# Shared expert: its first part's weights are loaded and split during routing, with weight buffers that outlive both stages

A Trainium2 kernel in raw Bass, reviewed for correctness before it was run.

## The reference

~~~python
import numpy as np
import jax
import jax.numpy as jnp
def _softmax(x, axis=-1):
    return jax.nn.softmax(x, axis=axis)
def _gelu(x):
    return jax.nn.gelu(x, approximate=True)
def _silu(x):
    return jax.nn.silu(x)
def _sigmoid(x):
    return jax.nn.sigmoid(x)
def _layernorm(x, axis=-1, eps=1e-05):
    m = jnp.mean(x, axis=axis, keepdims=True)
    v = jnp.var(x, axis=axis, keepdims=True)
    return (x - m) / jnp.sqrt(v + eps)
def _scatter_add(tgt, idx, src, axis=0):
    return tgt.at[idx].add(src)
def _segment_sum(src, seg, n):
    return jax.ops.segment_sum(src, seg, n)
kernel_name = 'mk_seq_postln_d1_jaxref_r8_0f6d5a'
def setup_inputs(seed: int=0):
    np.random.seed(seed)
    _w = jnp.asarray
    def _L0_attn_setup():
        import jax, jax.numpy as jnp
        import numpy as np
        import math
        DIM = 512
        N_HEADS = 32
        N_KV_HEADS = 8
        HEAD_DIM = DIM // N_HEADS
        N_REP = N_HEADS // N_KV_HEADS
        ROPE_BASE = 10000.0
        def apply_rotary_emb(x):
            b, s, h, d = x.shape
            inv_freq = 1.0 / ROPE_BASE ** (jnp.arange(0, d, 2, dtype=jnp.float32) / d)
            pos = jnp.arange(s, dtype=jnp.float32)
            ang = pos[:, None] * inv_freq[None, :]
            cos = jnp.cos(ang)[None, :, None, :]
            sin = jnp.sin(ang)[None, :, None, :]
            xr = x.reshape(b, s, h, d // 2, 2)
            x0, x1 = (xr[..., 0], xr[..., 1])
            out = jnp.stack([x0 * cos - x1 * sin, x0 * sin + x1 * cos], axis=-1)
            return out.reshape(b, s, h, d)
        key = jax.random.key(seed)
        ks = jax.random.split(key, 5)
        sc = 1.0 / math.sqrt(DIM)
        return {'x': jax.random.normal(ks[0], (2, 256, DIM), dtype=jnp.float32), 'Wq': jax.random.normal(ks[1], (DIM, N_HEADS * HEAD_DIM), dtype=jnp.float32) * sc, 'Wk': jax.random.normal(ks[2], (DIM, N_KV_HEADS * HEAD_DIM), dtype=jnp.float32) * sc, 'Wv': jax.random.normal(ks[3], (DIM, N_KV_HEADS * HEAD_DIM), dtype=jnp.float32) * sc, 'Wo': jax.random.normal(ks[4], (N_HEADS * HEAD_DIM, DIM), dtype=jnp.float32) * sc}
    _L0_attn_in = _L0_attn_setup()
    def _L0_ffn_setup():
        import jax, jax.numpy as jnp
        import numpy as np
        HIDDEN = 512
        MOE_INTER = 128
        SHARED_INTER = 512
        NUM_EXPERTS = 16
        TOP_K = 2
        def _moe_forward(x, gate_w, w_gate_up, w_down, shared_w_gate_up, shared_w_down):
            orig_shape = x.shape
            x2 = x.reshape(-1, orig_shape[-1])
            gu_s = x2 @ shared_w_gate_up.T
            g_s, u_s = jnp.split(gu_s, 2, axis=-1)
            shared_out = jax.nn.silu(g_s) * u_s @ shared_w_down.T
            logits = x2 @ gate_w.T
            probs = jax.nn.softmax(logits, axis=-1)
            topk_vals, topk_idx = jax.lax.top_k(probs, TOP_K)
            topk_vals = topk_vals / jnp.sum(topk_vals, axis=-1, keepdims=True)
            combine = jnp.sum(jax.nn.one_hot(topk_idx, NUM_EXPERTS, dtype=x2.dtype) * topk_vals[..., None], axis=1)
            gu = jnp.einsum('th,eih->eti', x2, w_gate_up)
            g, u = jnp.split(gu, 2, axis=-1)
            act = jax.nn.silu(g) * u
            out_e = jnp.einsum('eti,ehi->eth', act, w_down)
            moe_out = jnp.einsum('eth,te->th', out_e, combine)
            return (moe_out + shared_out).reshape(orig_shape)
        key = jax.random.key(seed)
        ks = jax.random.split(key, 6)
        s = 0.02
        hidden_states = jax.random.normal(ks[0], (2, 256, HIDDEN), dtype=jnp.float32)
        gate_w = jax.random.normal(ks[1], (NUM_EXPERTS, HIDDEN), dtype=jnp.float32) * s
        w_gate_up = jax.random.normal(ks[2], (NUM_EXPERTS, 2 * MOE_INTER, HIDDEN), dtype=jnp.float32) * s
        w_down = jax.random.normal(ks[3], (NUM_EXPERTS, HIDDEN, MOE_INTER), dtype=jnp.float32) * s
        shared_w_gate_up = jax.random.normal(ks[4], (2 * SHARED_INTER, HIDDEN), dtype=jnp.float32) * s
        shared_w_down = jax.random.normal(ks[5], (HIDDEN, SHARED_INTER), dtype=jnp.float32) * s
        return {'hidden_states': hidden_states, 'gate_w': gate_w, 'w_gate_up': w_gate_up, 'w_down': w_down, 'shared_w_gate_up': shared_w_gate_up, 'shared_w_down': shared_w_down}
    _L0_ffn_in = _L0_ffn_setup()
    _d = {'L0_attn_x': _L0_attn_in['x'], 'L0_attn_Wq': _L0_attn_in['Wq'], 'L0_attn_Wk': _L0_attn_in['Wk'], 'L0_attn_Wv': _L0_attn_in['Wv'], 'L0_attn_Wo': _L0_attn_in['Wo'], 'L0_ffn_gate_w': _L0_ffn_in['gate_w'], 'L0_ffn_w_gate_up': _L0_ffn_in['w_gate_up'], 'L0_ffn_w_down': _L0_ffn_in['w_down'], 'L0_ffn_shared_w_gate_up': _L0_ffn_in['shared_w_gate_up'], 'L0_ffn_shared_w_down': _L0_ffn_in['shared_w_down']}
    _x0 = _d['L0_attn_x']
    _d['L0_attn_x'] = jax.random.normal(jax.random.fold_in(jax.random.key(seed), 1), (2, 1024, 512), dtype=_x0.dtype)
    del _x0
    return _d
def reference(L0_attn_x, L0_attn_Wq, L0_attn_Wk, L0_attn_Wv, L0_attn_Wo, L0_ffn_gate_w, L0_ffn_w_gate_up, L0_ffn_w_down, L0_ffn_shared_w_gate_up, L0_ffn_shared_w_down):
    def _L0_attn_ref(x, Wq, Wk, Wv, Wo):
        import jax, jax.numpy as jnp
        import numpy as np
        import math
        DIM = 512
        N_HEADS = 32
        N_KV_HEADS = 8
        HEAD_DIM = DIM // N_HEADS
        N_REP = N_HEADS // N_KV_HEADS
        ROPE_BASE = 10000.0
        def apply_rotary_emb(x):
            b, s, h, d = x.shape
            inv_freq = 1.0 / ROPE_BASE ** (jnp.arange(0, d, 2, dtype=jnp.float32) / d)
            pos = jnp.arange(s, dtype=jnp.float32)
            ang = pos[:, None] * inv_freq[None, :]
            cos = jnp.cos(ang)[None, :, None, :]
            sin = jnp.sin(ang)[None, :, None, :]
            xr = x.reshape(b, s, h, d // 2, 2)
            x0, x1 = (xr[..., 0], xr[..., 1])
            out = jnp.stack([x0 * cos - x1 * sin, x0 * sin + x1 * cos], axis=-1)
            return out.reshape(b, s, h, d)
        b, s, _ = x.shape
        xq = (x @ Wq).reshape(b, s, N_HEADS, HEAD_DIM)
        xk = (x @ Wk).reshape(b, s, N_KV_HEADS, HEAD_DIM)
        xv = (x @ Wv).reshape(b, s, N_KV_HEADS, HEAD_DIM)
        xq = apply_rotary_emb(xq)
        xk = apply_rotary_emb(xk)
        xk = jnp.repeat(xk, N_REP, axis=2)
        xv = jnp.repeat(xv, N_REP, axis=2)
        scores = jnp.einsum('bqhd,bkhd->bhqk', xq, xk) / math.sqrt(HEAD_DIM)
        causal = jnp.tril(jnp.ones((s, s), dtype=bool))
        scores = jnp.where(causal[None, None], scores, -jnp.inf)
        probs = jax.nn.softmax(scores.astype(jnp.float32), axis=-1).astype(xq.dtype)
        out = jnp.einsum('bhqk,bkhd->bqhd', probs, xv).reshape(b, s, N_HEADS * HEAD_DIM)
        return out @ Wo
    def _L0_ffn_ref(hidden_states, gate_w, w_gate_up, w_down, shared_w_gate_up, shared_w_down):
        import jax, jax.numpy as jnp
        import numpy as np
        HIDDEN = 512
        MOE_INTER = 128
        SHARED_INTER = 512
        NUM_EXPERTS = 16
        TOP_K = 2
        def _moe_forward(x, gate_w, w_gate_up, w_down, shared_w_gate_up, shared_w_down):
            orig_shape = x.shape
            x2 = x.reshape(-1, orig_shape[-1])
            gu_s = x2 @ shared_w_gate_up.T
            g_s, u_s = jnp.split(gu_s, 2, axis=-1)
            shared_out = jax.nn.silu(g_s) * u_s @ shared_w_down.T
            logits = x2 @ gate_w.T
            probs = jax.nn.softmax(logits, axis=-1)
            topk_vals, topk_idx = jax.lax.top_k(probs, TOP_K)
            topk_vals = topk_vals / jnp.sum(topk_vals, axis=-1, keepdims=True)
            combine = jnp.sum(jax.nn.one_hot(topk_idx, NUM_EXPERTS, dtype=x2.dtype) * topk_vals[..., None], axis=1)
            gu = jnp.einsum('th,eih->eti', x2, w_gate_up)
            g, u = jnp.split(gu, 2, axis=-1)
            act = jax.nn.silu(g) * u
            out_e = jnp.einsum('eti,ehi->eth', act, w_down)
            moe_out = jnp.einsum('eth,te->th', out_e, combine)
            return (moe_out + shared_out).reshape(orig_shape)
        return _moe_forward(hidden_states, gate_w, w_gate_up, w_down, shared_w_gate_up, shared_w_down)
    x = L0_attn_x
    x = _layernorm(x + _L0_attn_ref(x, L0_attn_Wq, L0_attn_Wk, L0_attn_Wv, L0_attn_Wo), axis=-1)
    x = _layernorm(x + _L0_ffn_ref(x, L0_ffn_gate_w, L0_ffn_w_gate_up, L0_ffn_w_down, L0_ffn_shared_w_gate_up, L0_ffn_shared_w_down), axis=-1)
    return x
_drawn_inputs = setup_inputs
def setup_inputs(seed=0):
    import zlib
    import numpy as np
    out = dict(_drawn_inputs(seed))
    spreads = {}
    factors = {'L0_ffn_gate_w': 3.447, 'L0_ffn_w_gate_up': 3.226, 'L0_ffn_w_down': 3.227}
    for name, (base, spread) in spreads.items():
        noise = np.random.default_rng([zlib.crc32(name.encode()), seed]).standard_normal(out[name].shape)
        drawn = base * np.exp(spread * noise) if base else spread * noise
        out[name] = jnp.asarray(drawn.astype(out[name].dtype))
    for name, factor in factors.items():
        out[name] = (out[name] * factor).astype(out[name].dtype)
    return out
~~~

## The kernel before

This version passed the check below.

Parts that the change does not touch are left out, as marked.

~~~python
from contextlib import ExitStack
import concourse.bass as bass
from concourse import mybir
F32 = mybir.dt.float32
F32R = mybir.dt.float32r
BF16 = mybir.dt.bfloat16
I32 = mybir.dt.int32
ALU = mybir.AluOpType
ACT = mybir.ActivationFunctionType
AX = mybir.AxisListType
P = 128
BATCH, SEQ, DIM = 2, 1024, 512
TOKENS = BATCH * SEQ
HEADS, KV_HEADS, HEAD = 32, 8, 16
REP = HEADS // KV_HEADS
PAIRS = HEAD // 2
KC = DIM // P
CHUNK = 512
CHUNKS = TOKENS // CHUNK
KT = SEQ // P
GROUPS = BATCH * KV_HEADS
SETS = HEADS * PAIRS // P
SET_HEADS = P // PAIRS
COLS = 7
SCALE = HEAD ** -0.5
VW = 32
EXPERTS, INTER = 16, 128
SHARED = 512 // INTER
SLOT_TILES = 2 * TOKENS // P + EXPERTS
SAFE_NORM = 160.0
BOUND_ROW = 4 * HEAD + 2
LARGEST = 3.4028234663852886e38
DMA = 16
# ... lines 34 to 36 left out
def project_qkv(nc, x_t, w_qkv, cos, sin, ident_dram, q_s, k_s, m_s, values, ident, bound, loose):
    with ExitStack() as c:
        sb = lambda n, s, d=F32: c.enter_context(nc.sbuf_tensor(n, s, d))
        sem = lambda n: c.enter_context(nc.semaphore(n))
# ... lines 41 to 62 left out
        acc = [c.enter_context(nc.psum_tensor(f"acc{j}", [P, CHUNK], F32)) for j in range(COLS)]
        small = c.enter_context(nc.psum_tensor("small", [P, CHUNK], F32))
# ... lines 65 to 75 left out
        N_SETS = SETS + 1
        W_PARTS = [(2 * P * s, min(2 * P * (s + 1), COLS * P)) for s in range(N_SETS + 1)]
# ... lines 78 to 224 left out
        def _(pe):
# ... lines 226 to 228 left out
            with pe.Fori(0, CHUNKS) as n:
# ... lines 230 to 240 left out
                for j in range(COLS):
                    if j < 2 * N_SETS:
                        if j % 2 == 0:
                            pe.wait_ge(products, n * N_SETS + j // 2 + 1)
                            pe.wait_ge(w_split, j // 2 + 1)
                    else:
                        pe.wait_ge(v_copied, n + 1)
                        pe.wait_ge(w_split, len(W_PARTS))
                    terms = [(k, a, b) for k in range(KC) for a, b in ((w_hi, xh), (w_hi, xl), (w_lo, xh))]
                    for i, (k, a, b) in enumerate(terms):
# ... lines 251 to 267 left out
def exact_maxima(nc, q_s, k_s, m_s, ident, bound, loose):
    with ExitStack() as c:
        sb = lambda n, s, d=F32: c.enter_context(nc.sbuf_tensor(f"em_{n}", s, d))
        sem = lambda n: c.enter_context(nc.semaphore(f"em_{n}"))
# ... lines 272 to 275 left out
        score_ps = c.enter_context(nc.psum_tensor("em_score_ps", [P, SEQ], F32))
        turn_ps = c.enter_context(nc.psum_tensor("em_turn_ps", [KT, P], F32))
# ... lines 278 to 286 left out
        def _(sp):
            def body():
                with sp.Fori(0, GROUPS) as g:
                    b, kv = g // KV_HEADS, g % KV_HEADS
                    cols = bass.ds(b * SEQ, SEQ)
                    for r in range(REP):
# ... lines 293 to 300 left out
                        for copy in range(2):
                            sp.dma_start(q_st[2 * HEAD * copy:2 * HEAD * (copy + 1), :].bitcast(F32),
                                         q_s[bass.ds(kv * REP + r, 1), :, :, cols].rearrange("h a d t -> (h a d) t")
                                         ).then_inc(q_in, DMA)
                        sp.wait_ge(split, h + 1)
                        for part, src in enumerate((m_hi, m_lo)):
                            sp.dma_start(m_s[bass.ds(kv * REP + r, 1), part, cols].rearrange("h (t p) -> (h t) p", p=P),
# ... lines 308 to 318 left out
        def _(dve):
            def body():
# ... lines 321 to 323 left out
                with dve.Fori(0, GROUPS) as g:
                    for r in range(REP):
# ... lines 326 to 333 left out
                        dve.wait_ge(topped, (h + 1) * KT + 1)
                        nc.vector.tensor_scalar(minus[:], top[:], -1.0, None, ALU.mult).then_inc(negated, 1)
                        dve.wait_ge(stored, h * (2 * DMA) + 1)
                        dve.wait_ge(turned, h + 1)
                        nc.vector.tensor_copy(m_hi[:], turn_ps[:]).then_inc(high, 1)
                        dve.wait_ge(high, h + 1)
                        nc.vector.tensor_tensor(m_lo[:], turn_ps[:], m_hi[:], ALU.subtract).then_inc(split, 1)
                dve.wait_ge(cleared, 1)
            where_loose(dve, body)
# ... lines 343 to 361 left out
def attend(nc, q_s, k_s, m_s, values, bound, o_s, d_s):
    with ExitStack() as c:
        sb = lambda n, s, d=F32: c.enter_context(nc.sbuf_tensor(n, s, d))
        sem = lambda n: c.enter_context(nc.semaphore(n))
        ROWS = 4 * HEAD + 3
        SLOTS = 4
# ... lines 368 to 373 left out
        ring = [c.enter_context(nc.psum_tensor(f"ring{j}", [P, SEQ], F32)) for j in range(3)]
        out_ps = c.enter_context(nc.psum_tensor("out_ps", [P, SEQ], F32))
        loaded = [sem("loaded0"), sem("loaded1")]
        LOADS, STORES = 7, 2 * REP
# ... lines 378 to 381 left out
        UNIT = []
# ... lines 383 to 386 left out
        UNITS = len(UNIT)
        LAST = [max(u for u in range(UNITS) if UNIT[u][0] == kt) for kt in range(KT)]
        AHEAD = 6
        HALF = [(0, CHUNK), (CHUNK, SEQ)]
        SLOT = [u % 3 for u in range(UNITS - 1)] + [1]
        LAST_IN_SLOT = [max(v for v in range(-UNITS, u) if SLOT[v % UNITS] == SLOT[u]) for u in range(UNITS)]
# ... lines 393 to 400 left out
        WEIGH_AT = [6, 8, 10, 12, 14, 16, 17, 18, 20, 24, 26, 27]
# ... lines 402 to 405 left out
        def _(sp):
            def load(parity, b, kv, first=False):
                q, k, st = q_st[parity], k_st[parity], loaded[parity]
                head = kv * REP
                cols = bass.ds(b * SEQ, SEQ)
                for r in range(2):
                    sp.dma_start(q[32 * r:32 * r + 32, :, :].bitcast(F32),
                                 q_s[bass.ds(head, REP), :, :, cols].rearrange("h a d t -> (a d) h t")).then_inc(st, DMA)
                    for s in range(2):
                        at = 32 * r + HEAD * s
# ... lines 416 to 419 left out
                sp.dma_start(q[4 * HEAD:ROWS - 1, :, :].bitcast(F32),
                             m_s[bass.ds(head, REP), :, cols].rearrange("h a t -> a h t")).then_inc(st, DMA)
            load(0, 0, 0, first=True)
            load(1, 0, 1, first=True)
# ... lines 424 to 440 left out
            for parity in range(2):
                sp.wait_ge(loaded[parity], (GROUPS // 2 + 1) * LOADS * DMA)
                sp.wait_ge(out_stored[parity], GROUPS // 2 * STORES * DMA + 1)
        @block.scalar
# ... lines 445 to 460 left out
        def _(pool):
            def stage_v(parity, b, kv):
                nc.gpsimd.tensor_copy(v_st[parity][:, :, 0:HEAD],
                                      values[:, bass.ds(b * KT, KT), bass.ds(kv * HEAD, HEAD)]).then_inc(v_staged, 1)
            for p in range(2):
                nc.gpsimd.memset(k_st[p][4 * HEAD:P, :].bitcast(F32), 0.0).then_inc(blank, 1)
# ... lines 467 to 519 left out
        def _(pe):
# ... lines 521 to 544 left out
            pe.wait_ge(bounded, 2)
            pe.wait_ge(loaded[0], LOADS * DMA)
            for u in range(AHEAD):
                if u >= 3:
                    pe.wait_ge(expd, u - 2)
                score(0, u)
            with pe.Fori(0, GROUPS // 2) as i:
                for parity in range(2):
                    g = i * 2 + parity
                    for u in range(AHEAD, UNITS + AHEAD):
                        nxt, v = divmod(u, UNITS)
                        pe.wait_ge(expd, (g + nxt) * UNITS + LAST_IN_SLOT[v] + 1)
                        if u == UNITS:
                            pe.wait_ge(loaded[1 - parity], (i + 1 + parity) * (LOADS * DMA))
                        score(parity ^ nxt, v)
                        for kt, half in weigh_after[u]:
                            weigh(parity, g, kt, half)
def project_out(nc, x, w_o, w_gate, ident, o_s, d_s, r_s, x_s, rows, t_hi, t_lo, logits):
    with ExitStack() as c:
        sb = lambda n, s, d=F32: c.enter_context(nc.sbuf_tensor(f"po_{n}", s, d))
        sem = lambda n: c.enter_context(nc.semaphore(f"po_{n}"))
        ps = lambda n: c.enter_context(nc.psum_tensor(f"po_{n}", [P, CHUNK], F32))
        TILES = CHUNK // P
# ... lines 568 to 598 left out
        def _(sp):
            prime(sp, a_split, by=2 * KC)
            prime(sp, added, by=TILES + 1)
            sp.dma_start(den[:], d_s.rearrange("h (a b) -> (h a) b", b=den.shape[1])).then_inc(den_in, DMA)
            def load_sums(n):
                sp.dma_start(o_c[n % 2][:], o_s.rearrange("(c h) d t -> (h d) c t", c=KC)[:, :, n * CHUNK:(n + 1) * CHUNK]
# ... lines 605 to 607 left out
            sp.wait_ge(inverted, 1)
            sp.dma_start(r_s.rearrange("h (a b) -> (h a) b", b=den.shape[1]), den[:]).then_inc(inv_out, DMA)
            load_sums(1)
            sp.dma_start(wg[:], w_gate.rearrange("(c p) n -> p c n", p=P)).then_inc(wg_in, DMA)
# ... lines 612 to 626 left out
            for n in range(CHUNKS):
                sp.wait_ge(rows_kept, (n + 1) * TILES + TILES)
                sp.dma_start(x_s[n * CHUNK:(n + 1) * CHUNK, :].rearrange("(t p) d -> p t d", p=P),
                             rows[:, n * TILES:(n + 1) * TILES, :]).then_inc(rows_out, DMA)
            sp.wait_ge(rows_out, CHUNKS * DMA)
        @block.gpsimd
        def _(pool):
            with pool.Fori(0, CHUNKS // 2) as i:
                for p in range(2):
# ... lines 636 to 639 left out
                    for k in range(KC):
# ... lines 641 to 643 left out
                        pool.wait_ge(divided, n * KC + k + 1)
                        nc.gpsimd.tensor_tensor(a_lo[p][:, k, :], o_c[p][:, k, :], a_hi[p][:, k, :], ALU.subtract).then_inc(a_split, 1)
        @block.scalar
        def _(act):
            prime(act, rows_kept, by=TILES)
            act.wait_ge(wo_in, DMA)
            nc.scalar.activation(wo_hi[:], wo[:], ACT.Copy).then_inc(w_high, 1)
            act.wait_ge(wg_in, DMA)
            nc.scalar.activation(wg_hi[:], wg[:], ACT.Copy).then_inc(w_high, 1)
            act.wait_ge(eps_made, 1)
            with act.Fori(0, CHUNKS // 2) as i:
                for p in range(2):
                    n = i * 2 + p
                    for step in range(TILES + 2):
# ... lines 658 to 661 left out
                        if step >= 2:
                            t = step - 2
                            act.wait_ge(turned, n * TILES + t + 1)
                            nc.scalar.activation(t_hi[:, :, bass.ds(n * CHUNK + t * P, P)],
                                                 turn_ps[t][:].rearrange("p (k t) -> p k t", k=KC),
                                                 ACT.Copy).then_inc(turned_high, 1)
                            nc.scalar.activation(rows[:, bass.ds(n * TILES + t, 1), :], fresh[:, t:t + 1, :], ACT.Copy
                                                 ).then_inc(rows_kept, 1)
            for n in range(CHUNKS):
                act.wait_ge(gated, n + 1)
                nc.scalar.activation(logit_t[:, n * CHUNK:(n + 1) * CHUNK], turn_ps[n][:], ACT.Copy).then_inc(logit_kept, 1)
        @block.vector
        def _(dve):
# ... lines 675 to 677 left out
            nc.vector.memset(eps[:], 1e-5).then_inc(eps_made, 1)
            dve.wait_ge(w_high, 1)
            nc.vector.tensor_tensor(wo_lo[:], wo[:], wo_hi[:], ALU.subtract).then_inc(w_split, 1)
            dve.wait_ge(w_high, 2)
            nc.vector.tensor_tensor(wg_lo[:], wg[:], wg_hi[:], ALU.subtract).then_inc(w_split, 1)
            with dve.Fori(0, CHUNKS // 2) as i:
                for p in range(2):
                    n = i * 2 + p
                    for step in range(TILES + 4):
# ... lines 687 to 707 left out
                        if 2 <= step < TILES + 2:
                            t = step - 2
                            dve.wait_ge(scaled, n * TILES + t + 1)
                            nc.vector.tensor_scalar(fresh[:, t, :], fresh[:, t, :], moments[:, t, 0:1], scale[:, t:t + 1],
                                                    ALU.subtract, ALU.mult).then_inc(normed, 1)
                        if step >= 4:
                            t = step - 4
                            cols = bass.ds(n * CHUNK + t * P, P)
                            dve.wait_ge(turned_high, n * TILES + t + 1)
                            nc.vector.tensor_tensor(t_lo[:, :, cols], turn_ps[t][:].rearrange("p (k t) -> p k t", k=KC),
                                                    t_hi[:, :, cols], ALU.subtract).then_inc(turned_low, 1)
            for n in range(CHUNKS):
                dve.wait_ge(logit_back, n + 1)
# ... lines 721 to 725 left out
        def _(pe):
            prime(pe, projected, by=TILES + 1)
            pe.wait_ge(w_split, 2)
            with pe.Fori(0, CHUNKS // 2) as i:
                for p in range(2):
# ... lines 731 to 753 left out
                for j, (k, a, b) in enumerate(terms):
                    last = nc.tensor.matmul(turn_ps[n][:], a[:, k, :], b[:, k, n * CHUNK:(n + 1) * CHUNK], start=j == 0,
                                            stop=j == len(terms) - 1)
                last.then_inc(gated, 1)
            for n in range(CHUNKS):
                pe.wait_ge(logit_kept, n + 1)
                if n >= 2:
                    pe.wait_ge(logit_done, n - 1)
                for t in range(TILES):
                    last = nc.tensor.transpose(back_ps[n % 2][:, t * P:(t + 1) * P],
                                               logit_t[:, n * CHUNK + t * P:n * CHUNK + (t + 1) * P], ident[:])
                last.then_inc(logit_back, 1)
def shared_expert(nc, w_gate_up, w_down, rows, t_hi, t_lo, w_first, w_dn_all):
    with ExitStack() as c:
        sb = lambda n, s, d=F32: c.enter_context(nc.sbuf_tensor(f"ff_{n}", s, d))
        sem = lambda n: c.enter_context(nc.semaphore(f"ff_{n}"))
        ps = lambda n: c.enter_context(nc.psum_tensor(f"ff_{n}", [P, CHUNK], F32))
        TILES = CHUNK // P
        GU = 2 * INTER
        w_gu = [sb(f"w_gu{p}", [P, KC, GU]) for p in range(2)]
        w_dn = [sb(f"w_dn{p}", [P, DIM]) for p in range(2)]
        gu_hi = [sb(f"gu_hi{p}", [P, KC, GU], F32R) for p in range(2)]
        gu_lo = [sb(f"gu_lo{p}", [P, KC, GU], F32R) for p in range(2)]
        dn_hi = [sb(f"dn_hi{p}", [P, DIM], F32R) for p in range(2)]
        dn_lo = [sb(f"dn_lo{p}", [P, DIM], F32R) for p in range(2)]
        gate = [sb(f"gate{j}", [P, CHUNK]) for j in range(2)]
        act_f = [sb(f"act_f{j}", [P, CHUNK]) for j in range(2)]
        act_hi = [sb(f"act_hi{j}", [P, CHUNK], F32R) for j in range(2)]
        act_lo = [sb(f"act_lo{j}", [P, CHUNK], F32R) for j in range(2)]
        gate_ps = [ps(f"gate_ps{j}") for j in range(2)]
        up_ps = [ps(f"up_ps{j}") for j in range(2)]
        y_ps = [ps(f"y_ps{t}") for t in range(TILES)]
        w_in, ahead = [sem(f"w_in{p}") for p in range(2)], sem("ahead")
        w_high, w_split = sem("w_high"), sem("w_split")
        gated, upped, silued = sem("gated"), sem("upped"), sem("silued")
        acted, act_high, act_split = sem("acted"), sem("act_high"), sem("act_split")
        downed, added = sem("downed"), sem("added")
        LOADS = 2
        block = c.enter_context(nc.Block())
        @block.sync
        def _(sp):
            prime(sp, w_split, by=2)
            with sp.Fori(0, SHARED // 2) as i:
                for p in range(2):
                    e = i * 2 + p
                    sp.wait_ge(w_split, e + 1)
                    sp.dma_start(w_gu[p][:], w_gate_up[bass.ds(e, 1)].rearrange("e (k p) n -> p (e k) n", p=P)
                                 ).then_inc(w_in[p], DMA)
                    sp.dma_start(w_dn[p][:], w_down[bass.ds(e, 1)].rearrange("e p n -> p (e n)")).then_inc(w_in[p], DMA)
            for e in range(EXPERTS):
                sp.dma_start(w_first[:, e, :], w_gate_up[SHARED + e, 0:P, :]).then_inc(ahead, DMA)
                sp.dma_start(w_dn_all[:, e, :], w_down[SHARED + e]).then_inc(ahead, DMA)
            sp.wait_ge(ahead, 2 * EXPERTS * DMA)
        @block.scalar
        def _(act):
            prime(act, silued, by=2)
            def high_weights(p, e, pair):
                act.wait_ge(w_in[p], (pair + 1) * (LOADS * DMA))
                act.wait_ge(downed, e * (CHUNKS * TILES) + 1)
                nc.scalar.activation(gu_hi[p][:], w_gu[p][:], ACT.Copy)
                nc.scalar.activation(dn_hi[p][:], w_dn[p][:], ACT.Copy).then_inc(w_high, 1)
            def pair_of_parts(i, final=False):
                for p in range(2):
                    e = i * 2 + p
                    for n in range(CHUNKS):
                        j = n % 2
                        u = e * CHUNKS + n
                        act.wait_ge(gated, u + 1)
                        act.wait_ge(acted, u + 1)
                        nc.scalar.activation(gate[j][:], gate_ps[j][:], ACT.Silu).then_inc(silued, 1)
                        act.wait_ge(acted, u + 3)
                        act.wait_ge(downed, u * TILES + (CHUNKS - 1) * TILES + 1)
                        nc.scalar.activation(act_hi[j][:], act_f[j][:], ACT.Copy).then_inc(act_high, 1)
                        if n == 1 and not (final and p == 1):
                            high_weights(1 - p, e + 1, i + p)
            high_weights(0, 0, 0)
            with act.Fori(0, SHARED // 2 - 1) as i:
                pair_of_parts(i)
            pair_of_parts(SHARED // 2 - 1, final=True)
        @block.gpsimd
        def _(pool):
            with pool.Fori(0, SHARED // 2) as i:
                for p in range(2):
                    pool.wait_ge(w_high, i * 2 + p + 1)
                    nc.gpsimd.tensor_tensor(gu_lo[p][:], w_gu[p][:], gu_hi[p][:], ALU.subtract)
                    nc.gpsimd.tensor_tensor(dn_lo[p][:], w_dn[p][:], dn_hi[p][:], ALU.subtract).then_inc(w_split, 1)
        @block.vector
        def _(dve):
            prime(dve, acted, by=2)
            prime(dve, added, by=TILES)
            with dve.Fori(0, SHARED // 2) as i:
                for p in range(2):
                    for n in range(CHUNKS):
                        j = n % 2
                        u = (i * 2 + p) * CHUNKS + n
                        dve.wait_ge(upped, u + 1)
                        dve.wait_ge(silued, u + 3)
                        nc.vector.tensor_tensor(act_f[j][:], up_ps[j][:], gate[j][:], ALU.mult).then_inc(acted, 1)
                        dve.wait_ge(act_high, u + 1)
                        nc.vector.tensor_tensor(act_lo[j][:], act_f[j][:], act_hi[j][:], ALU.subtract).then_inc(act_split, 1)
                        for t in range(TILES):
                            row = rows[:, n * TILES + t, :]
                            dve.wait_ge(downed, u * TILES + t + 2 + CHUNKS * TILES)
                            nc.vector.tensor_tensor(row, row, y_ps[t][:], ALU.add).then_inc(added, 1)
            dve.wait_ge(added, SHARED * CHUNKS * TILES + TILES)
        @block.tensor
        def _(pe):
            prime(pe, downed, by=CHUNKS * TILES + 1)
            def gate_and_up(p, e, n):
                j = n % 2
                u = e * CHUNKS + n
                if n == 0:
                    pe.wait_ge(w_split, e + 3)
                cols = slice(n * CHUNK, (n + 1) * CHUNK)
                for bank, first, done in ((gate_ps[j], 0, gated), (up_ps[j], INTER, upped)):
                    if done is gated:
                        pe.wait_ge(silued, u + 1)
                    else:
                        pe.wait_ge(acted, u + 1)
                    terms = [(k, a, b) for k in range(KC) for a, b in
                             ((gu_hi[p], t_hi), (gu_hi[p], t_lo), (gu_lo[p], t_hi))]
                    for m, (k, a, b) in enumerate(terms):
                        last = nc.tensor.matmul(bank[:], a[:, k, first:first + INTER], b[:, k, cols], start=m == 0,
                                                stop=m == len(terms) - 1)
                    last.then_inc(done, 1)
            def down(p, e, n):
                j = n % 2
# ... lines 881 to 883 left out
                    pe.wait_ge(added, u * TILES + t + 1)
                    terms = ((act_hi[j], dn_hi[p]), (act_hi[j], dn_lo[p]), (act_lo[j], dn_hi[p]))
                    for m, (a, b) in enumerate(terms):
                        last = nc.tensor.matmul(y_ps[t][:], a[:, t * P:(t + 1) * P], b[:], start=m == 0, stop=m == 2)
                    last.then_inc(downed, 1)
            def pair_of_parts(i, final=False):
                for p in range(2):
                    e = i * 2 + p
                    for n in range(CHUNKS):
                        if n + 1 < CHUNKS:
                            gate_and_up(p, e, n + 1)
                        elif not (final and p == 1):
                            gate_and_up(1 - p, e + 1, 0)
                        down(p, e, n)
            gate_and_up(0, 0, 0)
            with pe.Fori(0, SHARED // 2 - 1) as i:
                pair_of_parts(i)
            pair_of_parts(SHARED // 2 - 1, final=True)
def route(nc, logits, slots, weights, table, owner):
    with ExitStack() as c:
        T = TOKENS // P
        TE = [P, T, EXPERTS]
        sb = lambda n, s, d=F32: c.enter_context(nc.sbuf_tensor(f"ro_{n}", s, d))
        sem = lambda n: c.enter_context(nc.semaphore(f"ro_{n}"))
        order, eq, cand, first, second, place = [sb(n, TE) for n in ("order", "eq", "cand", "first", "second", "place")]
        mask = sb("mask", TE, BF16)
        top, pick, low_top, total, inv_total = [sb(n, [P, T]) for n in ("top", "pick", "low_top", "total", "inv_total")]
        earlier, every = sb("earlier", [P, P], BF16), sb("every", [P, P], BF16)
        limits = sb("limits", [P, EXPERTS, T])
        before = sb("before", [P, EXPERTS, EXPERTS])
        over, shift = sb("over", [P, EXPERTS, T]), sb("shift", [P, EXPERTS, EXPERTS])
# ... lines 915 to 917 left out
        owner_f = sb("owner_f", [P, SLOT_TILES])
        slot_f, tile_f, lane_f = [sb(n, [P, 2 * T]) for n in ("slot_f", "tile_f", "lane_f")]
        tile_i = sb("tile_i", [P, 2 * T], I32)
        lane_no, slot_tile = sb("lane_no", [P, 1, P]), sb("slot_tile", [P, 1, SLOT_TILES])
        token, token_tile = sb("token", [P, 1]), sb("token_tile", [P, 2, T])
        in_lane = sb("in_lane", [P, 2 * T, P], BF16)
        in_tile = sb("in_tile", [P, 2 * T, SLOT_TILES])
        by_token = sb("by_token", [P, 2 * T, 2, SLOT_TILES], BF16)
        high_id = sb("high_id", [P, SLOT_TILES])
        rank_ps = c.enter_context(nc.psum_tensor("ro_rank_ps", [P, T, EXPERTS], F32))
        count_ps = c.enter_context(nc.psum_tensor("ro_count_ps", [P, EXPERTS], F32))
        table_ps = c.enter_context(nc.psum_tensor("ro_table_ps", [P, 2, SLOT_TILES], F32))
        made, lowered, exped, chosen = sem("made"), sem("lowered"), sem("exped"), sem("chosen")
        masked, ranked, spread, tabled = sem("masked"), sem("ranked"), sem("spread"), sem("tabled")
        block = c.enter_context(nc.Block())
        @block.gpsimd
        def _(pool):
            CONSTANTS = 0
            def make(made_by):
                nonlocal CONSTANTS
                CONSTANTS += 1
                made_by.then_inc(made, 1)
                pool.wait_ge(made, CONSTANTS)
            def count_up(tile, pattern, base=0, lanes=0):
                make(nc.gpsimd.iota(tile[:], pattern=pattern, base=base, channel_multiplier=lanes,
                                    allow_small_or_imprecise_dtypes=True))
            count_up(order, [[0, T], [-1, EXPERTS]], base=EXPERTS)
            for ones in (every, earlier, before):
                make(nc.gpsimd.memset(ones[:], 1.0))
            make(nc.gpsimd.affine_select(out=earlier[:], in_=earlier[:], compare_op=ALU.is_ge, fill=0.0, base=-1,
                                         pattern=[[1, P]], channel_multiplier=-1))
            make(nc.gpsimd.affine_select(out=before[:], in_=before[:], compare_op=ALU.is_ge, fill=0.0, base=-1,
                                         pattern=[[1, EXPERTS], [-1, EXPERTS]], channel_multiplier=0))
            count_up(limits, [[0, EXPERTS], [P, T]])
            count_up(tile_no, [[1, SLOT_TILES], [0, EXPERTS]])
            count_up(lane_no, [[0, 1], [1, P]])
            count_up(slot_tile, [[0, 1], [1, SLOT_TILES]])
            count_up(token, [[0, 1]], lanes=1)
            count_up(token_tile, [[0, 2], [1, T]])
        CONSTANTS = 12
        @block.scalar
        def _(act):
            act.wait_ge(lowered, 1)
            nc.scalar.activation(logits[:], logits[:], ACT.Exp).then_inc(exped, 1)
        @block.vector
        def _(dve):
            done = 0
            def step(made_by):
                nonlocal done
                done += 1
                made_by.then_inc(chosen, 1)
                dve.wait_ge(chosen, done)
            tt, reduce = nc.vector.tensor_tensor, nc.vector.tensor_reduce
            wide = lambda v, shape=TE: v.unsqueeze(2).to_broadcast(shape)
            tall = lambda v, shape=TE: v.unsqueeze(1).to_broadcast(shape)
            def pick_largest(value, best, hot):
                step(reduce(best[:], value[:], AX.X, ALU.max))
# ... lines 975 to 979 left out
            step(reduce(top[:], logits[:], AX.X, ALU.max))
            tt(logits[:], logits[:], wide(top[:]), ALU.subtract).then_inc(lowered, 1)
            dve.wait_ge(exped, 1)
            pick_largest(logits, top, first)
# ... lines 984 to 1040 left out
def experts(nc, w_gate_up, w_first, w_dn, ident, x_s, y_s, rows, slots, weights, table, owner, out):
    with ExitStack() as c:
        T = TOKENS // P
        DEPTH = 4
        BATCH_T = 4
        sb = lambda n, s, d=F32: c.enter_context(nc.sbuf_tensor(f"ex_{n}", s, d))
        sem = lambda n: c.enter_context(nc.semaphore(f"ex_{n}"))
        ps = lambda n, w: c.enter_context(nc.psum_tensor(f"ex_{n}", [P, w], F32))
# ... lines 1049 to 1074 left out
        def _(sp):
            prime(sp, *stored)
            for e in range(EXPERTS):
                sp.dma_start(w_rest[:, e], w_gate_up[SHARED + e, P:DIM, :].rearrange("(k p) n -> p k n", p=P)).then_inc(w_in, DMA)
            with sp.Fori(0, SLOT_TILES // DEPTH) as i:
                for j in range(DEPTH):
                    tile = i * DEPTH + j
                    sp.wait_ge(y_kept, tile + 3)
                    sp.dma_start(y_s[bass.ds(tile * P, P), :], y[j][:]).then_inc(stored[j], DMA)
            for t in range(T):
                sp.wait_ge(normed, t + 1)
                sp.dma_start(out[t * P:(t + 1) * P, :], rows[:, t, :]).then_inc(finished, DMA)
            sp.wait_ge(finished, T * DMA)
        @block.gpsimd
        def _(pool):
            nc.gpsimd.memset(eps[:], 1e-5).then_inc(eps_made, 1)
            for tile in range(SLOT_TILES):
                if tile >= DEPTH:
                    pool.wait_ge(turned, tile - DEPTH + 1)
                nc.gpsimd.indirect_dma_start(x_g[tile % DEPTH][:], None, x_s[:], bass.IndirectOffsetOnAxis(
                    ap=table[:, tile:tile + 1], axis=0)).then_inc(gathered[tile % DEPTH], DMA)
            for j in range(DEPTH):
                pool.wait_ge(stored[j], SLOT_TILES // DEPTH * DMA + 1)
            for t in range(T):
                for choice in range(2):
# ... lines 1100 to 1103 left out
                    nc.gpsimd.indirect_dma_start(y_g[n % (2 * DEPTH)][:], None, y_s[:], bass.IndirectOffsetOnAxis(
                        ap=slots[:, at:at + 1], axis=0)).then_inc(returned[n % (2 * DEPTH)], DMA)
        @block.scalar
        def _(act):
            prime(act, kept, by=2)
            with act.Fori(0, SLOT_TILES // DEPTH) as i:
                for j in range(DEPTH):
# ... lines 1111 to 1113 left out
                    act.wait_ge(gated, tile + 1)
                    nc.scalar.activation(x_t[b][:], x_ps[b][:].rearrange("p (k t) -> p k t", k=KC), ACT.Copy).then_inc(kept, 1)
                    act.wait_ge(gated, tile + 3)
                    act.wait_ge(acted, tile + 1)
                    nc.scalar.activation(gate[b][:], gu_ps[b][:, 0:INTER], ACT.Silu).then_inc(silued, 1)
            act.wait_ge(eps_made, 1)
            for t0 in range(0, T, BATCH_T):
# ... lines 1121 to 1128 left out
        def _(dve):
            prime(dve, acted, y_kept, act_kept, by=2)
            def keep_result(j, tile, i):
                dve.wait_ge(downed, tile + 3)
                dve.wait_ge(stored[j], i * DMA + 1)
                nc.vector.tensor_copy(y[j][:], y_ps[j % 2][:]).then_inc(y_kept, 1)
            def activate(j, tile, i=None):
                b = j % 2
                dve.wait_ge(silued, tile + 1)
                dve.wait_ge(act_turned, tile + 1)
                nc.vector.tensor_tensor(acts[b][:], gu_ps[b][:, INTER:2 * INTER], gate[b][:], ALU.mult).then_inc(acted, 1)
                if i is not None:
                    keep_result((j - 1) % DEPTH, tile - 1, i)
# ... lines 1142 to 1157 left out
            for t0 in range(0, T, BATCH_T):
                for t in range(t0, t0 + BATCH_T):
                    for choice in range(2):
# ... lines 1161 to 1164 left out
                        nc.vector.scalar_tensor_tensor(rows[:, t, :], y_g[n % (2 * DEPTH)][:], weights[:, choice, t:t + 1],
                                                       rows[:, t, :], ALU.mult, ALU.add).then_inc(summed, 1)
                    dve.wait_ge(summed, 2 * t + 2)
                    nc.vector.bn_stats(stats[:, t, :], rows[:, t, :]).then_inc(counted, 1)
                for t in range(t0, t0 + BATCH_T):
                    dve.wait_ge(counted, t + 1)
# ... lines 1171 to 1173 left out
        def _(pe):
# ... lines 1175 to 1181 left out
            def turn_acts(b, tile):
                pe.wait_ge(acted, tile + 3)
                pe.wait_ge(act_kept, tile + 1)
                nc.tensor.transpose(t_ps[b][:, 0:P], acts[b][:], ident[:]).then_inc(act_turned, 1)
            def gate_and_up(b, tile, e):
                pe.wait_ge(kept, tile + 3)
                pe.wait_ge(acted, tile + 1)
# ... lines 1189 to 1208 left out
            turn(1, 1, 0)
            pe.wait_ge(w_in, EXPERTS * DMA)
            gate_and_up(0, 0, owner_of(0))
            with pe.Fori(0, SLOT_TILES // DEPTH - 1) as i:
# ... lines 1213 to 1219 left out
def layer(nc, ins, out):
    with ExitStack() as c:
        dram = lambda n, *s: nc.dram_tensor(n, s, F32).ap()
# ... lines 1223 to 1226 left out
        sb = lambda n, s, d=F32: c.enter_context(nc.sbuf_tensor(n, s, d))
        ident = sb("ident", [P, P])
        bound, loose = sb("bound", [P, 1]), sb("loose", [1, 1], I32)
        with nc.sbuf_tensor("values", [P, TOKENS // P, P], F32) as values:
            project_qkv(nc, ins["x_t"], ins["w_qkv"], ins["cos"], ins["sin"], ins["ident"], q_s, k_s, m_s, values, ident,
                        bound, loose)
            exact_maxima(nc, q_s, k_s, m_s, ident, bound, loose)
            attend(nc, q_s, k_s, m_s, values, bound, o_s, d_s)
        rows = sb("rows", [P, TOKENS // P, DIM])
        logits = sb("logits", [P, TOKENS // P, EXPERTS])
        slots = sb("slots", [P, 2 * TOKENS // P], I32)
        weights = sb("weights", [P, 2, TOKENS // P])
        table = sb("table", [P, SLOT_TILES], I32)
        owner = sb("owner", [P, SLOT_TILES], I32)
        with nc.sbuf_tensor("t_hi", [P, KC, TOKENS], F32R) as t_hi, nc.sbuf_tensor("t_lo", [P, KC, TOKENS], F32R) as t_lo:
            project_out(nc, ins["x"], ins["w_o"], ins["w_gate"], ident, o_s, d_s, r_s, x_s, rows, t_hi, t_lo, logits)
            route(nc, logits, slots, weights, table, owner)
            w_first = c.enter_context(nc.sbuf_tensor("w_first", [P, EXPERTS, 2 * INTER], F32, side="right"))
            w_dn = c.enter_context(nc.sbuf_tensor("w_dn_all", [P, EXPERTS, DIM], F32, side="right"))
            shared_expert(nc, ins["w_gate_up"], ins["w_down"], rows, t_hi, t_lo, w_first, w_dn)
        experts(nc, ins["w_gate_up"], w_first, w_dn, ident, x_s, y_s, rows, slots, weights, table, owner, out)
def arrange(a):
    import numpy as np
    f = lambda n: np.asarray(a[n])
    x = f("L0_attn_x").reshape(TOKENS, DIM)
    w_q = f("L0_attn_Wq").reshape(DIM, SETS, SET_HEADS * PAIRS, 2)
    w_k = f("L0_attn_Wk").reshape(DIM, KV_HEADS * PAIRS, 2)
    cols = [w_k[:, :, 0], w_k[:, :, 0], w_k[:, :, 1], w_k[:, :, 1]]
    for s in range(SETS):
        cols += [w_q[:, s, :, 0], w_q[:, s, :, 1]]
    cols.append(f("L0_attn_Wv"))
    inv_freq = (1.0 / np.float32(10000.0) ** (np.arange(0, HEAD, 2, dtype=np.float32) / np.float32(HEAD))).astype(np.float32)
    ang = np.arange(SEQ, dtype=np.float32)[None, :] * np.tile(inv_freq, SET_HEADS)[:, None]
# ... lines 1260 to 1272 left out
def kernel(**inputs):
# ... lines 1274 to 1277 left out
    ins = {n: nc.dram_tensor(f"in_{n}", v.shape, mybir.dt.from_np(v.dtype), kind="ExternalInput").ap() for n, v in arrays.items()}
    out = nc.dram_tensor("out", (TOKENS, DIM), F32, kind="ExternalOutput").ap()
# ... lines 1280 to 1283 left out
~~~

## The change

The shared expert used to begin by waiting for its first weights to arrive from DRAM and to be split into high and low halves. This version allocates the six pairs of weight buffers in `layer` and has `route` load and split part 0, since the sync, scalar and Pool engines have little to do there. `shared_expert` then handles only parts 1 to 3 and can issue its first gate matmul at once. Loads for parts 1 and 2 need no wait, and part 3 waits until part 1 has been split.

~~~diff
--- before.py
+++ after.py
@@ -762,21 +762,18 @@
                 for t in range(TILES):
                     last = nc.tensor.transpose(back_ps[n % 2][:, t * P:(t + 1) * P],
                                                logit_t[:, n * CHUNK + t * P:n * CHUNK + (t + 1) * P], ident[:])
                 last.then_inc(logit_back, 1)
-def shared_expert(nc, w_gate_up, w_down, rows, t_hi, t_lo, w_first, w_dn_all):
+def load_part(sp, e, w_gate_up, w_down, w_gu, w_dn, done):
+    sp.dma_start(w_gu[:], w_gate_up[e].rearrange("(k p) n -> p k n", p=P)).then_inc(done, DMA)
+    sp.dma_start(w_dn[:], w_down[e]).then_inc(done, DMA)
+def shared_expert(nc, w_gate_up, w_down, part_weights, rows, t_hi, t_lo, w_first, w_dn_all):
     with ExitStack() as c:
         sb = lambda n, s, d=F32: c.enter_context(nc.sbuf_tensor(f"ff_{n}", s, d))
         sem = lambda n: c.enter_context(nc.semaphore(f"ff_{n}"))
         ps = lambda n: c.enter_context(nc.psum_tensor(f"ff_{n}", [P, CHUNK], F32))
         TILES = CHUNK // P
-        GU = 2 * INTER
-        w_gu = [sb(f"w_gu{p}", [P, KC, GU]) for p in range(2)]
-        w_dn = [sb(f"w_dn{p}", [P, DIM]) for p in range(2)]
-        gu_hi = [sb(f"gu_hi{p}", [P, KC, GU], F32R) for p in range(2)]
-        gu_lo = [sb(f"gu_lo{p}", [P, KC, GU], F32R) for p in range(2)]
-        dn_hi = [sb(f"dn_hi{p}", [P, DIM], F32R) for p in range(2)]
-        dn_lo = [sb(f"dn_lo{p}", [P, DIM], F32R) for p in range(2)]
+        w_gu, w_dn, gu_hi, gu_lo, dn_hi, dn_lo = part_weights
         gate = [sb(f"gate{j}", [P, CHUNK]) for j in range(2)]
         act_f = [sb(f"act_f{j}", [P, CHUNK]) for j in range(2)]
         act_hi = [sb(f"act_hi{j}", [P, CHUNK], F32R) for j in range(2)]
         act_lo = [sb(f"act_lo{j}", [P, CHUNK], F32R) for j in range(2)]
@@ -791,25 +788,21 @@
         LOADS = 2
         block = c.enter_context(nc.Block())
         @block.sync
         def _(sp):
-            prime(sp, w_split, by=2)
-            with sp.Fori(0, SHARED // 2) as i:
-                for p in range(2):
-                    e = i * 2 + p
-                    sp.wait_ge(w_split, e + 1)
-                    sp.dma_start(w_gu[p][:], w_gate_up[bass.ds(e, 1)].rearrange("e (k p) n -> p (e k) n", p=P)
-                                 ).then_inc(w_in[p], DMA)
-                    sp.dma_start(w_dn[p][:], w_down[bass.ds(e, 1)].rearrange("e p n -> p (e n)")).then_inc(w_in[p], DMA)
+            for e in range(1, SHARED):
+                if e == SHARED - 1:
+                    sp.wait_ge(w_split, e - 2)
+                load_part(sp, e, w_gate_up, w_down, w_gu[e % 2], w_dn[e % 2], w_in[e % 2])
             for e in range(EXPERTS):
                 sp.dma_start(w_first[:, e, :], w_gate_up[SHARED + e, 0:P, :]).then_inc(ahead, DMA)
                 sp.dma_start(w_dn_all[:, e, :], w_down[SHARED + e]).then_inc(ahead, DMA)
             sp.wait_ge(ahead, 2 * EXPERTS * DMA)
         @block.scalar
         def _(act):
             prime(act, silued, by=2)
-            def high_weights(p, e, pair):
-                act.wait_ge(w_in[p], (pair + 1) * (LOADS * DMA))
+            def high_weights(p, e, load):
+                act.wait_ge(w_in[p], load * (LOADS * DMA))
                 act.wait_ge(downed, e * (CHUNKS * TILES) + 1)
                 nc.scalar.activation(gu_hi[p][:], w_gu[p][:], ACT.Copy)
                 nc.scalar.activation(dn_hi[p][:], w_dn[p][:], ACT.Copy).then_inc(w_high, 1)
             def pair_of_parts(i, final=False):
@@ -824,20 +817,18 @@
                         act.wait_ge(acted, u + 3)
                         act.wait_ge(downed, u * TILES + (CHUNKS - 1) * TILES + 1)
                         nc.scalar.activation(act_hi[j][:], act_f[j][:], ACT.Copy).then_inc(act_high, 1)
                         if n == 1 and not (final and p == 1):
-                            high_weights(1 - p, e + 1, i + p)
-            high_weights(0, 0, 0)
+                            high_weights(1 - p, e + 1, i + 1)
             with act.Fori(0, SHARED // 2 - 1) as i:
                 pair_of_parts(i)
             pair_of_parts(SHARED // 2 - 1, final=True)
         @block.gpsimd
         def _(pool):
-            with pool.Fori(0, SHARED // 2) as i:
-                for p in range(2):
-                    pool.wait_ge(w_high, i * 2 + p + 1)
-                    nc.gpsimd.tensor_tensor(gu_lo[p][:], w_gu[p][:], gu_hi[p][:], ALU.subtract)
-                    nc.gpsimd.tensor_tensor(dn_lo[p][:], w_dn[p][:], dn_hi[p][:], ALU.subtract).then_inc(w_split, 1)
+            for e in range(1, SHARED):
+                pool.wait_ge(w_high, e)
+                nc.gpsimd.tensor_tensor(gu_lo[e % 2][:], w_gu[e % 2][:], gu_hi[e % 2][:], ALU.subtract)
+                nc.gpsimd.tensor_tensor(dn_lo[e % 2][:], w_dn[e % 2][:], dn_hi[e % 2][:], ALU.subtract).then_inc(w_split, 1)
         @block.vector
         def _(dve):
             prime(dve, acted, by=2)
             prime(dve, added, by=TILES)
@@ -858,13 +849,13 @@
             dve.wait_ge(added, SHARED * CHUNKS * TILES + TILES)
         @block.tensor
         def _(pe):
             prime(pe, downed, by=CHUNKS * TILES + 1)
-            def gate_and_up(p, e, n):
+            def gate_and_up(p, e, n, split=None):
                 j = n % 2
                 u = e * CHUNKS + n
-                if n == 0:
-                    pe.wait_ge(w_split, e + 3)
+                if n == 0 and split is not None:
+                    pe.wait_ge(w_split, split)
                 cols = slice(n * CHUNK, (n + 1) * CHUNK)
                 for bank, first, done in ((gate_ps[j], 0, gated), (up_ps[j], INTER, upped)):
                     if done is gated:
                         pe.wait_ge(silued, u + 1)
@@ -892,15 +883,15 @@
                     for n in range(CHUNKS):
                         if n + 1 < CHUNKS:
                             gate_and_up(p, e, n + 1)
                         elif not (final and p == 1):
-                            gate_and_up(1 - p, e + 1, 0)
+                            gate_and_up(1 - p, e + 1, 0, split=e + 1)
                         down(p, e, n)
             gate_and_up(0, 0, 0)
             with pe.Fori(0, SHARED // 2 - 1) as i:
                 pair_of_parts(i)
             pair_of_parts(SHARED // 2 - 1, final=True)
-def route(nc, logits, slots, weights, table, owner):
+def route(nc, logits, slots, weights, table, owner, w_gate_up, w_down, part_weights):
     with ExitStack() as c:
         T = TOKENS // P
         TE = [P, T, EXPERTS]
         sb = lambda n, s, d=F32: c.enter_context(nc.sbuf_tensor(f"ro_{n}", s, d))
@@ -926,11 +917,16 @@
         high_id = sb("high_id", [P, SLOT_TILES])
         rank_ps = c.enter_context(nc.psum_tensor("ro_rank_ps", [P, T, EXPERTS], F32))
         count_ps = c.enter_context(nc.psum_tensor("ro_count_ps", [P, EXPERTS], F32))
         table_ps = c.enter_context(nc.psum_tensor("ro_table_ps", [P, 2, SLOT_TILES], F32))
+        w_gu, w_dn, gu_hi, gu_lo, dn_hi, dn_lo = part_weights
+        w_in, w_high, w_split = sem("w_in"), sem("w_high"), sem("w_split")
         made, lowered, exped, chosen = sem("made"), sem("lowered"), sem("exped"), sem("chosen")
         masked, ranked, spread, tabled = sem("masked"), sem("ranked"), sem("spread"), sem("tabled")
         block = c.enter_context(nc.Block())
+        @block.sync
+        def _(sp):
+            load_part(sp, 0, w_gate_up, w_down, w_gu[0], w_dn[0], w_in)
         @block.gpsimd
         def _(pool):
             CONSTANTS = 0
             def make(made_by):
@@ -953,13 +949,20 @@
             count_up(lane_no, [[0, 1], [1, P]])
             count_up(slot_tile, [[0, 1], [1, SLOT_TILES]])
             count_up(token, [[0, 1]], lanes=1)
             count_up(token_tile, [[0, 2], [1, T]])
+            pool.wait_ge(w_high, 1)
+            nc.gpsimd.tensor_tensor(gu_lo[0][:], w_gu[0][:], gu_hi[0][:], ALU.subtract).then_inc(w_split, 1)
+            nc.gpsimd.tensor_tensor(dn_lo[0][:], w_dn[0][:], dn_hi[0][:], ALU.subtract).then_inc(w_split, 1)
+            pool.wait_ge(w_split, 2)
         CONSTANTS = 12
         @block.scalar
         def _(act):
             act.wait_ge(lowered, 1)
             nc.scalar.activation(logits[:], logits[:], ACT.Exp).then_inc(exped, 1)
+            act.wait_ge(w_in, 2 * DMA)
+            nc.scalar.activation(gu_hi[0][:], w_gu[0][:], ACT.Copy)
+            nc.scalar.activation(dn_hi[0][:], w_dn[0][:], ACT.Copy).then_inc(w_high, 1)
         @block.vector
         def _(dve):
             done = 0
             def step(made_by):
@@ -1237,14 +1240,20 @@
         slots = sb("slots", [P, 2 * TOKENS // P], I32)
         weights = sb("weights", [P, 2, TOKENS // P])
         table = sb("table", [P, SLOT_TILES], I32)
         owner = sb("owner", [P, SLOT_TILES], I32)
-        with nc.sbuf_tensor("t_hi", [P, KC, TOKENS], F32R) as t_hi, nc.sbuf_tensor("t_lo", [P, KC, TOKENS], F32R) as t_lo:
+        with ExitStack() as until_shared:
+            scoped = lambda n, s, d: until_shared.enter_context(nc.sbuf_tensor(n, s, d))
+            t_hi, t_lo = scoped("t_hi", [P, KC, TOKENS], F32R), scoped("t_lo", [P, KC, TOKENS], F32R)
             project_out(nc, ins["x"], ins["w_o"], ins["w_gate"], ident, o_s, d_s, r_s, x_s, rows, t_hi, t_lo, logits)
-            route(nc, logits, slots, weights, table, owner)
+            pair = lambda n, shape, d: [scoped(f"{n}{p}", shape, d) for p in range(2)]
+            gu, dn = [P, KC, 2 * INTER], [P, DIM]
+            part_weights = (pair("part_gu", gu, F32), pair("part_dn", dn, F32), pair("part_gu_hi", gu, F32R),
+                            pair("part_gu_lo", gu, F32R), pair("part_dn_hi", dn, F32R), pair("part_dn_lo", dn, F32R))
+            route(nc, logits, slots, weights, table, owner, ins["w_gate_up"], ins["w_down"], part_weights)
             w_first = c.enter_context(nc.sbuf_tensor("w_first", [P, EXPERTS, 2 * INTER], F32, side="right"))
             w_dn = c.enter_context(nc.sbuf_tensor("w_dn_all", [P, EXPERTS, DIM], F32, side="right"))
-            shared_expert(nc, ins["w_gate_up"], ins["w_down"], rows, t_hi, t_lo, w_first, w_dn)
+            shared_expert(nc, ins["w_gate_up"], ins["w_down"], part_weights, rows, t_hi, t_lo, w_first, w_dn)
         experts(nc, ins["w_gate_up"], w_first, w_dn, ident, x_s, y_s, rows, slots, weights, table, owner, out)
 def arrange(a):
     import numpy as np
     f = lambda n: np.asarray(a[n])
~~~

## The check

The check is the build for the chip, then a run in the instruction-level simulator with its race detector on. The run must end, and the outputs must be finite and agree with the reference within bounds. The ways it can end:

A. it passes
B. a data race: two accesses to the same memory (SBUF, PSUM or DRAM) that nothing orders, a PSUM bank conflict among them
C. a semaphore race: a wait that different increments can meet, or an increment or clear that is not ordered with a wait and can change what the wait sees
D. deadlock or hang: instructions wait on each other for ever, whether the build finds the cycle, the simulator stops, or the run times out
E. NaN or inf turns up in an output or on the way
F. wrong values: finite, but they differ from the reference by more than the check allows
G. a read of memory that was never written or still holds another tile's data, or an access out of bounds
H. the build refuses the kernel: no space, an operand or instruction that the hardware rules do not allow, or a check of the builder such as low-precision accumulation
I. the chip stops the program with an error

## The review, before the run

`SHARED` is 4, so the new loops run e = 1, 2, 3, and buffer e % 2 alternates 1, 0, 1.

**Handover from `route` to `shared_expert`, the place that deserves the least trust.** PE now runs `gate_and_up(0, 0, 0)` with `split=None`, so no semaphore of its own block orders it behind the split.
- In `route`, two DMAs raise `w_in` to 32. Scalar waits `2 * DMA`, writes `gu_hi[0]` and `dn_hi[0]`, and raises `w_high`.
- Pool waits for `w_high`, writes both low halves, and ends with `pool.wait_ge(w_split, 2)`. Pool therefore cannot reach the block's end before all four tiles are complete.
- The rest is the barrier between blocks. The earlier version already needed it for SP's first weight load, into space that `route` had freed.

**SP loads in `shared_expert`.**
- e=1 fills buffer 1, which nobody has used.
- e=2 overwrites `w_gu[0]` and `w_dn[0]`. Their only readers were Scalar and Pool in `route`, both covered by that final Pool wait.
- e=3 waits for `w_split` >= 1. This means Pool has finished part 1, and Scalar finished before it through `w_high`.

**`w_in` counts.** Buffer 0 receives 32 in all, and buffer 1 receives 32 and then 64. `high_weights(1 - p, e + 1, i + 1)` gives:
- part 1 waits for `w_in[1]` >= 32;
- part 2 waits for `w_in[0]` >= 32;
- part 3 waits for `w_in[1]` >= 64.

The e=3 increments cannot meet part 1's wait, because their DMAs are issued only after part 1's split.

**`w_split` without its prime.** PE waits `split=e + 1`: 1, 2 and 3 for parts 1, 2 and 3. Pool raises it once per part after `w_high` >= e. The old prime of 2 and the old waits `e + 3` and `e + 1` are all gone together.

**Overwriting the split tiles.** `downed` starts at 17. Part 2 waits for 33, all 16 downs of part 0. Part 3 waits for 49. Pool's low halves follow through `w_high`. Part 1 waits for 17, which is correct for a first use.

**Deadlock.** Scalar reaches part e+1's weights at n=1, and PE needs them at n=3 of part e, as before. SP's one wait before a load depends on Scalar and Pool work in part 0, which needs no later DMA. In `route`, Pool waits for Scalar only after all 12 constants are made, so Vector can raise `lowered`.

**SBUF space.** Persistent tiles with `t_hi` and `t_lo` take about 100.6 KB per partition. Part weights are 6 × 4096 + 6 × 2048 = 36,864 bytes.
- `route` adds roughly 40 KB, reaching about 178 KB. The Trainium skill's SBUF page gives about 208 KiB usable on trn2.
- `shared_expert` holds the same tiles as before: 36,864, plus 16,384, plus 49,152 on the right side.
- Exit order on the left stack stays last-in, first-out.

**New overlaps of addresses.** `route`'s last tiles may now lie under `w_first`/`w_dn_all`. Those are allocated after `route` exits, and their DMAs follow the barrier and SP's `w_split` wait. Part weights lie where `project_out`'s tiles were. The visible users of those tiles finish before Vector's last `logit_back` wait or SP's `rows_out` wait.

**Shapes.** `w_gate_up[e].rearrange("(k p) n -> p k n", p=P)` is [128, 4, 256], matching `gu`. `w_down[e]` is [128, 512]. Integer indexing of this kind was already used for the expert weights.

**Numerics.** The same copies, subtractions and matmul terms run on the same values. Nothing is read before it is written.

**PSUM.** PE's first write now comes sooner after `route`'s Vector reads. The old `w_split` chain involved no Vector work either: what orders them was and remains the barrier, and with it PE's waits on `spread` and on the `acted` that Vector primes.

Chances: A 92%, B 4%, C 1%, D 1%, E 0.3%, F 0.5%, G 0.4%, H 0.7%, I 0.1%.

Forecast: A.

## The result

The version passed the check.

## Which parts matter

Each of these was run through the same check:

- the change without its part at lines 795 to 811 (from `prime(sp, w_split, by=2)`) of the kernel before: deadlocked ("DeadlockException: Deadlock detected! / simulate(): machine quiescent with 13 timeline(s) still parked — deadlock: /   core 0 I-4010: parked on SemWait { wait: SyncWait { sync_type: semaphore, id: 205, ant_name: Some("ff_w_in1"), wait_mode: sem_ge_imm, wait_value: Some(64), wait_reg: None }, receive_overhead_ns: 4 }")

## Why

The version passed, and the counts explain why. The risky move is that part 0's load and split left `shared_expert`, so the numbers of `w_in`, `w_high` and `w_split` there had to be counted again from part 1.

**Part 0's hand-over.** In `route`, `load_part` raises `w_in` to 32. Scalar waits `2 * DMA`, copies the high halves and raises `w_high`. Pool waits `w_high` >= 1, subtracts twice and stops at `pool.wait_ge(w_split, 2)`. All four split tiles are therefore finished before Pool leaves its stream.

PE then starts `gate_and_up(0, 0, 0)` with no wait on a split. What carries Pool's finish to PE is the ordering between consecutive blocks. Its code is not printed. The earlier version already leaned on it: SP's first load went into buffers allocated after `route` had freed its tiles, behind no wait but the one on the primed `w_split`.

**The `w_in` counts.** SP loads parts 1, 2 and 3 into buffers 1, 0 and 1. `w_in[1]` reaches 32 and then 64, and `w_in[0]` reaches 32. `high_weights(1 - p, e + 1, i + 1)` now takes a number of loads, and `load * (LOADS * DMA)` gives 32, 32 and 64 for parts 1, 2 and 3.

**The run with a part left out.** Restoring lines 795 to 811 brings back the old load loop and `(pair + 1) * (LOADS * DMA)` together, while the one call left still passes `i + 1`.
- At trip 0, p = 0, n = 1, Scalar asks for `w_in[1]` >= 64, the value and semaphore in the message.
- By then SP has passed its waits for 1 and 2 on the primed `w_split`. It has loaded buffer 1 once, so the count stands at 32. It stops before e = 2 at `w_split` >= 3.
- The second load of buffer 1, for e = 3, comes later still in SP's stream.
- The third `w_split` increment must come from Pool. Pool waits for `w_high` >= 1, which Scalar raises only after the wait where it is parked.

So Scalar waits for SP, SP for Pool and Pool for Scalar. By the same counts, the old `(pair + 1)` under the new load loop would close a cycle too: e = 3 waits for part 1's split, which waits for 64 (not run).

**Overwriting.** SP holds part 3 behind `w_split` >= `e - 2` = 1, so part 1 has been split before its raw weights are replaced. Dropping that wait would let the load land under readers of `w_gu[1]` (not run). The split tiles are guarded as before: part 2 waits for `downed` >= 33 and part 3 for 49, out of a start of 17 and 16 per part.

**The `split` numbers.** Without the prime, PE waits for 1, 2 and 3, and Pool raises `w_split` once for each of parts 1, 2 and 3. Keeping the old wait in `gate_and_up` would ask for 3 already at part 0, before Pool can raise it at all, and for 4 at part 1, more than Pool's three increments give (not run).

**Space.** The 36,864 bytes of part weights now coexist with `route`'s tiles. The build accepted that.

**Not settled.** No run removes Pool's last wait in `route` or tests the block boundary alone. The one reduced run restores the load loop and the `high_weights` count at once, so it does not test them apart.

## On a chip

No chip run or timing is shown. The Trainium skill's SBUF page says a VectorE instruction with two SBUF inputs contends with a GpSimd instruction that reads SBUF, and that the later one blocks; Pool's new subtractions in `route` may meet Vector's work there, so how much the early split gains is open. That PE's first matmul stays behind Pool's split rests on the block boundary, whose code is left out.

## The review in hindsight

The forecast of a pass was right. The deciding step was the `w_in` table: part 1 at 32, part 2 at 32 and part 3 at 64, set against loads that alternate between buffers 1, 0 and 1. The run with the part left out failed on exactly that table, with `ff_w_in1` asked for 64 where the first load gives 32. The deadlock paragraph also held, since SP's one wait before a weight load depends on work that needs no later DMA.

The place named as least trusted, PE's start without a semaphore, was closed by appeal to the block boundary and to the earlier version's reliance on it. The review's example of that reliance, SP's first load over `route`'s freed space, is one the print shows. The pass agrees with the appeal without testing it alone. No real flaw shows in the steps that carried the forecast.

## What to carry to other kernels

When the first item of a pipelined loop moves to an earlier stage, recount every semaphore of that loop from its new first item: primes, producers' increments and each waiter's formula. Check that caller and callee still mean the same unit; here `i + 1` as a number of loads is right, while the same argument read as a pair index asked for 64 where 32 was due, and the kernel deadlocked. Then find what orders the moved work before its first consumer: here the block boundary, with the stage that did it also waiting for its own completion before it ends, as `pool.wait_ge(w_split, 2)` does.
